# A change to a kernel

A Trainium2 kernel in raw Bass. Each change is traced through the code before it is run; then its result is given, and at the end why.

## The inputs

From the reference program:

~~~python
kernel_name = 'mk_gnn_preln_d4_gnn_r32_d9e126'
~~~

The reference program's inputs, by name, type and shape:

~~~text
x: float32 [3125, 16]
src: int32 [100000]
dst: int32 [100000]
edge_attr_16: float32 [100000, 16]
edge_type_8: int32 [100000]
edge_weight: float32 [100000]
L0_gnn_edge_emb: float32 [8, 256]
L0_gnn_w_ih: float32 [48, 16]
L0_gnn_w_hh: float32 [48, 16]
L0_gnn_b_ih: float32 [48]
L0_gnn_b_hh: float32 [48]
L1_gnn_W_msg: float32 [16, 256]
L1_gnn_b_msg: float32 [256]
L1_gnn_W_attn: float32 [16, 256]
L1_gnn_b_attn: float32 [256]
L2_gnn_w0: float32 [16, 128]
L2_gnn_b0: float32 [128]
L2_gnn_w1: float32 [128, 128]
L2_gnn_b1: float32 [128]
L2_gnn_w2: float32 [128, 128]
L2_gnn_b2: float32 [128]
L2_gnn_w3: float32 [128, 16]
L2_gnn_b3: float32 [16]
L3_gnn_W1: float32 [64, 32]
L3_gnn_b1: float32 [64]
L3_gnn_W2: float32 [16, 64]
L3_gnn_b2: float32 [16]
~~~

## The kernel

This version passes the check below. Parts that the changes do not touch are left out, as marked.

~~~python
from contextlib import ExitStack
import concourse.bass as bass
from concourse import mybir
ALU = mybir.AluOpType
ACT = mybir.ActivationFunctionType
AX = mybir.AxisListType
F32 = mybir.dt.float32
I32 = mybir.dt.int32
BF16 = mybir.dt.bfloat16
FP16 = mybir.dt.float16
P = 128
N, E, D = 3125, 100000, 16
NB = -(-N // P)
NP = NB * P
# ... lines 15 to 17 left out
SC = EC // NS
TB = 8
NT = -(-2 * ((E + NB * (2 * P - 1)) // (2 * P)) // (2 * TB)) * 2 * TB
# ... lines 21 to 28 left out
KP = len(PARTS) * K17
BT = 8
NT2 = -(-(E // P + NB * NB) // (2 * BT)) * 2 * BT
SLOTS2 = NT2 * P
WIDTH_SLOTS = 32
# ... lines 34 to 39 left out
    def sb(name, shape, dt=F32):
        return ctx.enter_context(nc.sbuf_tensor(f"{stage}_{name}", shape, dt))
    def ps(name, shape, dt=F32):
        return ctx.enter_context(nc.psum_tensor(f"{stage}_{name}", shape, dt))
    def sem(name):
        made = nc.alloc_semaphore(f"{stage}_{name}")
        ctx.callback(PAST.append, made)
        return made
# ... lines 48 to 54 left out
def record_keys(nc, a, m):
    with ExitStack() as ctx:
        sb, ps, sem = makers(nc, ctx, "rec")
# ... lines 58 to 73 left out
        def _(sp):
# ... lines 75 to 88 left out
            sp.dma_start(whole, hole[:, None, :].to_broadcast([P, NT // 32, 32 * REC])).then_inc(holes_s, 16)
            sp.dma_start(m.slots2[0:SLOTS2, :].rearrange("(p c n) k -> p c (n k)", p=P, n=64),
                         hole2[:, :, :].rearrange("p n k -> p (n k)")[:, None, :].to_broadcast([P, NT2 // 64, 128])).then_inc(holes_s, 16)
# ... lines 92 to 103 left out
        def _(dve):
# ... lines 105 to 118 left out
            nc.vector.tensor_single_scalar(tmp2_i[:, :], dst_i[:, :], P - 1, ALU.bitwise_and).then_inc(mid, 1)
# ... lines 120 to 128 left out
            nc.vector.tensor_single_scalar(tmp2_i[:, :], src_i[:, :], P - 1, ALU.bitwise_and).then_inc(mid, 1)
# ... lines 130 to 134 left out
            nc.vector.scalar_tensor_tensor(edges[:, :, FIELDS + TIX], src_i[:, :], 8.0, typ_i[:, :], ALU.mult, ALU.add).then_inc(rec, 1)
# ... lines 136 to 154 left out
        def _(act):
            for c in range(4):
                act.wait_ge(feat_in, 16 * (c + 1))
                nc.scalar.copy(edges[:, c * SC:(c + 1) * SC, 0:D],
                               feat[:, :].rearrange("p (c d) -> p c d", d=D)).then_inc(feat_free, 1)
def histogram(nc, m):
    with ExitStack() as ctx:
        sb, ps, sem = makers(nc, ctx, "hist")
        hot_lo, hot_slo = sb("hot_lo", [EP, 2, NS, P], BF16), sb("hot_slo", [EP, 2, NS, P], BF16)
        hot_hi, hot_shi = sb("hot_hi", [EP, 2, NS, NB], BF16), sb("hot_shi", [EP, 2, NS, NB], BF16)
        by_dst, by_src, small = ps("by_dst", [NB, NS * P]), ps("by_src", [NB, P]), ps("small", [P, 512])
# ... lines 166 to 172 stand in the diff
        used_d = [sem("used_d0"), sem("used_d1")]
        used_s = [sem("used_s0"), sem("used_s1")]
        counted, step, mm, root_s = sem("counted"), sem("step"), sem("mm"), sem("root_s")
        block = ctx.enter_context(nc.Block())
        def column(t, s):
            return t[:, :].rearrange("p (j s) -> p j s", j=NS)[:, :, bass.ds(s, 1)]
        def one_hots(eng, lo, hi, lo_f, hi_f, s, h):
            eng.tensor_tensor(lo[:, h], column(lo_f, s).to_broadcast([EP, NS, P]),
                              m.iota_row[0:EP, None, :].to_broadcast([EP, NS, P]), ALU.is_equal)
            return eng.tensor_tensor(hi[:, h], column(hi_f, s).to_broadcast([EP, NS, NB]),
                                     m.iota_row[0:EP, None, 0:NB].to_broadcast([EP, NS, NB]), ALU.is_equal)
        @block.vector
        def _(dve):
# ... lines 186 to 197 left out
            nc.vector.tensor_tensor_scan(incl[:, :], one[:, :], tot[:, :], 0.0, ALU.mult, ALU.add).then_inc(step, 1)
            nc.vector.tensor_tensor(deg[:, :], tot[:, :], by_src[:, :], ALU.add).then_inc(step, 1)
# ... lines 200 to 204 left out
            nc.vector.tensor_scalar(tiles[:, :], tiles_i[:, 1:2], 2.0, None, ALU.mult).then_inc(step, 1)
# ... lines 206 to 210 left out
            nc.vector.scalar_tensor_tensor(m.first[:, 0, :], start[:, 0:1].to_broadcast([NB, P]), float(P), incl[:, :],
                                           ALU.mult, ALU.add).then_inc(step, 1)
# ... lines 213 to 215 left out
            nc.vector.tensor_scalar(past[:, :], m.iota_tiles[0:NB, :], start[:, 1:2], None, ALU.is_ge).then_inc(step, 1)
            dve.wait_ge(step, 16)
            nc.vector.scalar_tensor_tensor(m.blk_hot[:, :], m.iota_tiles[0:NB, :], start[:, 0:1], past[:, :], ALU.is_ge,
                                           ALU.subtract)
            dve.wait_ge(mm, 2)
            h = NT // 2
            nc.vector.tensor_scalar(blk_f[:, :].rearrange("o (a t) -> o a t", a=2), blk_ps[:, :, 0:h], float(NB - 1), None,
# ... lines 223 to 229 stand in the diff
        @block.scalar
        def _(act):
            act.wait_ge(step, 19)
            nc.scalar.activation(m.dis[:, :], root[:, :], ACT.Sqrt).then_inc(root_s, 1)
        @block.tensor
        def _(pe):
            for ap in (by_dst[:, :], by_src[:, :]):
                nc.tensor.matmul(ap, m.zero_row[0:1, 0:NB], m.zero_row[0:1, 0:ap.shape[1]], start=True, stop=True,
                                 skip_group_check=True)
            for h in range(2):
                pe.sem_inc(used_d[h], 1)
                pe.sem_inc(used_s[h], 1)
            with pe.Fori(0, SC // 2) as i:
                for h in range(2):
                    pe.wait_ge(hot_d[h], i + 1)
                    for j in range(NS):
                        last = nc.tensor.matmul(by_dst[:, j * P:(j + 1) * P], hot_hi[:, h, j, :], hot_lo[:, h, j, :],
                                                start=False, stop=True, skip_group_check=True)
                    last.then_inc(used_d[h], 1)
                    pe.wait_ge(hot_s[h], i + 1)
                    for j in range(NS):
                        last = nc.tensor.matmul(by_src[:, :], hot_shi[:, h, j, :], hot_slo[:, h, j, :],
                                                start=False, stop=True, skip_group_check=True)
# ... lines 253 to 256 left out
            pe.sem_inc(counted, 1)
            pe.wait_ge(step, 8)
            nc.tensor.matmul(small[0:NB, 0:1], m.above[0:NB, 0:NB], tiles[:, :], start=True, stop=True)
            nc.tensor.matmul(small[:, 64:64 + NB], deg[:, :], m.ident[0:NB, 0:NB], start=True, stop=True).then_inc(mm, 1)
# ... lines 261 to 265 left out
def rank_and_scatter(nc, m):
    with ExitStack() as ctx:
        sb, ps, sem = makers(nc, ctx, "rank")
        pair = lambda n: [sem(n + "0"), sem(n + "1")]
# ... lines 270 to 285 left out
        turns = SC // 2
# ... lines 287 to 290 left out
        def _(sp):
            with sp.Fori(0, turns) as i:
                for h in range(2):
                    sp.wait_ge(row_used[h], i + 1)
                    sp.dma_start(key_row[:, h], key_rows[bass.ds(2 * i + h, 1)].to_broadcast([EP, NS, EP])).then_inc(row_in[h], 16)
                    sp.dma_start(hi_row[:, h], hi_rows[bass.ds(2 * i + h, 1)].to_broadcast([NB, NS, EP])).then_inc(row_in[h], 16)
        @block.vector
        def _(dve):
            for h in range(2):
                dve.sem_inc(row_used[h], 1)
# ... lines 301 to 310 left out
            def place(i, h):
# ... lines 312 to 318 left out
                nc.vector.tensor_tensor(picked[:, :, :], found[h][:, :, :], hot_lo[:, h], ALU.mult).then_inc(chain, 1)
# ... lines 320 to 326 left out
                nc.vector.tensor_single_scalar(pos[:, 2, :], pos[:, 0, :], P - 1, ALU.bitwise_and).then_inc(chain, 1)
# ... lines 328 to 340 left out
        def _(act):
            act.wait_ge(seeded, 1)
            with act.Fori(0, turns) as i:
                for h in range(2):
                    s = 2 * i + h
                    act.wait_ge(counted[1 - h], i + 1 + h)
                    nc.scalar.copy(next_sb[:, h], next_ps[:, :]).then_inc(state[h], 1)
                    act.wait_ge(sent[h], i * 64 + 16)
                    nc.scalar.copy(staged[:, h], edges[:, :, bass.ds(s, 1), :].rearrange("p j o k -> p j (o k)")).then_inc(rec_in[h], 1)
        @block.tensor
        def _(pe):
            nc.tensor.matmul(next_ps[:, :], m.ident[0:NB, 0:NB], m.first[:, :, :].rearrange("p j l -> p (j l)"),
                             start=True, stop=True, skip_group_check=True).then_inc(seeded, 1)
# ... lines 354 to 384 left out
        sb, ps, sem = makers(nc, ctx, "wts")
        zeroed, loaded, marks, step, all_in, spread = sem("zeroed"), sem("loaded"), sem("marks"), sem("step"), sem("all_in"), sem("spread")
# ... lines 387 to 451 left out
def unpack(nc, m):
    with ExitStack() as ctx:
        sb, ps, sem = makers(nc, ctx, "un")
# ... lines 455 to 458 left out
        kept, step, part_s, turned_s, out_s = sem("kept"), sem("step"), sem("part_s"), sem("turned_s"), sem("out_s")
# ... lines 460 to 464 left out
        def _(sp):
            def turn(q, h):
# ... lines 467 to 472 left out
        def _(dve):
            nc.vector.tensor_copy(m.ident_bf[:, :], m.ident[:, :]).then_inc(step, 1)
            def turn(q, h):
# ... lines 476 to 490 left out
        def _(pe):
            pe.wait_ge(step, 1)
            def turn(q, h):
# ... lines 494 to 501 left out
        def _(act):
            def turn(q, h):
# ... lines 504 to 517 left out
        sb, ps, sem = makers(nc, ctx, "seg")
# ... lines 519 to 523 left out
        near, flags, saved, reread, back_s, step = sem("near"), sem("flags"), sem("saved"), sem("reread"), sem("back_s"), sem("step")
# ... lines 525 to 574 left out
def bucket_order(nc, m):
    part = NT // 8
    turns, wide = NT // 32, 32 * NB
    with ExitStack() as ctx:
        sb, ps, sem = makers(nc, ctx, "bo")
        src_i, hi_i, lo_i = (sb(n, [P, NT], I32) for n in ("src_i", "hi_i", "lo_i"))
        real, hi, hot = sb("real", [P, NT]), sb("hi", [P, NT]), sb("hot", [P, NT, NB], BF16)
# ... lines 582 to 589 left out
        rec_s, row_s, kept = sem("rec_s"), sem("row_s"), sem("kept")
# ... lines 591 to 663 left out
        def _(pe):
# ... lines 665 to 679 left out
            for c in range(8):
                for d in range(c + 1):
                    mask = later if d == c else ones
                    nc.tensor.matmul(base_ps[:, c * NB:(c + 1) * NB], mask[0:part, 0:part], cnt[:, d, :], start=d == 0, stop=False,
                                     skip_group_check=True)
                if c == 0:
# ... lines 686 to 688 left out
                    nc.tensor.matmul(small[:, 3 * NB:4 * NB], ones_f[:, :], tiles[:, :], start=True, stop=True,
                                     skip_group_check=True).then_inc(sums_s, 1)
# ... lines 691 to 721 left out
def bucket_table(nc, m):
    with ExitStack() as ctx:
        sb, ps, sem = makers(nc, ctx, "bt")
        iota, past = sb("iota", [NB, NT2]), sb("past", [NB, 2, NT2], BF16)
        mark, mark_bf, row = sb("mark", [NB, 1]), sb("mark_bf", [NB, 1], BF16), sb("row", [1, NB * NB])
# ... lines 727 to 729 left out
        iota_s, mark_s, past_s, used, step, saved, row_in, ended = map(sem, names)
# ... lines 731 to 778 left out
def adjacency(nc, m):
    total = NT2 // BT
    with ExitStack() as ctx:
        sb, ps, sem = makers(nc, ctx, "adj")
        rec, fld = sb("rec", [P, NT2, 2]), sb("fld", [P, 5, NT2])
        part, rest = sb("part", [P, NT2], BF16), sb("rest", [P, NT2])
        iota16, zeros = sb("iota16", [P, P], FP16), sb("zeros", [P, 512])
        now = sb("now", [P, 2, 5, BT])
        hot, heavy = sb("hot", [P, 2, BT, P], BF16), sb("heavy", [P, 2, BT, 3, P], BF16)
        whole = sb("whole", [P, GROUPS, 512])
        sums = ps("sums", [P, 8 * 512])
        names = ("rec_in", "step", "now_s", "hot_s", "done", "evac", "copied", "cleared")
        rec_in, step, now_s, hot_s, done, evac, copied, cleared = map(sem, names)
# ... lines 792 to 807 left out
        def _(dve):
# ... lines 809 to 825 left out
            def turn(q, h):
                n = 2 * q + h
                wait(dve, done, (n - 1) * BT)
                nc.vector.tensor_copy(now[:, h, :, :], fld[:, :, bass.ds(n * BT, BT)]).then_inc(now_s, 1)
# ... lines 830 to 839 left out
        def _(act):
            act.wait_ge(cleared, 1)
            def strip(s):
                _, until = nc.values_load_multi_w_load_instructions(m.marks[0:1, bass.ds(s, 1), :].rearrange("o s k -> o (s k)"),
                                                                    engines=[mybir.EngineType.Activation], min_val=0, max_val=NT2)
                for k in range(GROUPS):
# ... lines 846 to 848 left out
                    nc.scalar.copy(whole[:, k, :], sums[:, k * 512:(k + 1) * 512]).then_inc(copied, 1)
                    act.wait_ge(copied, GROUPS * s + k + 1)
                    nc.scalar.copy(sums[:, k * 512:(k + 1) * 512], zeros[:, :]).then_inc(evac, 1 if k < GROUPS - 1 else 2)
# ... lines 852 to 855 left out
        def _(pe):
            clear(nc, m, sums[:, :]).then_inc(evac, 8)
            def turn(q, h):
                n = 2 * q + h
                _, at = nc.values_load_multi_w_load_instructions(
                    m.table[0:1, bass.ds(n * BT, BT), :].rearrange("o t k -> o (t k)"), engines=[mybir.EngineType.PE], min_val=0,
                    max_val=(WIDTH_SLOTS - 1) * P)
# ... lines 863 to 875 left out
def normalise(nc, m, stage):
    with ExitStack() as ctx:
        sb, ps, sem = makers(nc, ctx, stage)
        mean, var, sq, eps = sb("mean", [P, NB]), sb("var", [P, NB]), sb("sq", [P, NB, D]), sb("eps", [P, 1])
        step, var_s, root_s = sem("step"), sem("var_s"), sem("root_s")
# ... lines 881 to 883 left out
        def _(dve):
# ... lines 885 to 887 left out
            nc.vector.tensor_scalar(mean[:, :], mean[:, :], 1.0 / D, None, ALU.mult).then_inc(step, 1)
            dve.wait_ge(step, 2)
            nc.vector.tensor_tensor(m.h[:, :, :], m.x[:, :, :], mean[:, :, None].to_broadcast(wide), ALU.subtract).then_inc(step, 1)
            dve.wait_ge(step, 3)
            nc.vector.tensor_tensor(sq[:, :, :], m.h[:, :, :], m.h[:, :, :], ALU.mult).then_inc(step, 1)
# ... lines 893 to 897 left out
            nc.vector.tensor_tensor(m.h[:, :, :], m.h[:, :, :], var[:, :, None].to_broadcast(wide), ALU.mult).then_inc(step, 1)
# ... lines 899 to 904 left out
def type_table(nc, m):
    with ExitStack() as ctx:
        sb, ps, sem = makers(nc, ctx, "typ")
# ... lines 908 to 916 left out
        def _(act):
            act.wait_ge(one, 1)
            act.wait_ge(turned_s, 1)
            nc.scalar.copy(m.ht[0:D, :], turned[:, :]).then_inc(rows_s, 1)
# ... lines 921 to 923 left out
    with ExitStack() as ctx:
        sb, ps, sem = makers(nc, ctx, "tab")
# ... lines 926 to 929 left out
        def _(pe):
            for b in range(NB):
                last = nc.tensor.matmul(table[:, b * P:(b + 1) * P], m.ht[0:D, b * P:(b + 1) * P], m.emb[:, :], start=True,
                                        stop=True, skip_group_check=True)
            last.then_inc(made, 1)
        @block.scalar
        def _(act):
            act.wait_ge(made, 1)
            nc.scalar.copy(prod[:, :], table[:, :]).then_inc(out_s, 1)
# ... lines 939 to 942 left out
                         prod[:, :].rearrange("q (b c) -> q b c", b=NB)).then_inc(saved, 16)
            sp.wait_ge(saved, 16)
def slot_field(m, t0, n, k):
    return m.fields[:, bass.ds(t0, n), k]
# ... lines 947 to 954 stand in the diff
        w = min(512, cols - c)
        last = nc.tensor.matmul(ap[:, c:c + w], m.zero_row[0:1, 0:rows], m.zero_row[0:1, 0:w], start=True, stop=True,
                                skip_group_check=True)
    return last
def aggregate_typed(nc, m):
    with ExitStack() as ctx:
        sb, ps, sem = makers(nc, ctx, "at")
        pair = lambda n: [sem(n + "0"), sem(n + "1")]
        idx, hot = sb("idx", [P, 2, TB], I32), sb("hot", [P, 2, TB, P])
        ring, extra = sb("ring", [P, 2, TB, D]), sb("extra", [P, 2, TB, 2])
        sums = ps("sums", [P, 512])
        idx_s, hot_s, used = pair("idx_s"), pair("hot_s"), pair("used")
        gathered = [pair("gathered0"), pair("gathered1")]
# ... lines 968 to 970 left out
        def _(dve):
            with dve.Fori(0, IT) as i:
                for h in range(2):
                    t0 = (2 * i + h) * TB
                    dve.wait_ge(used[h], i + 1)
                    nc.vector.tensor_copy(idx[:, h, :], slot_field(m, t0, TB, TIX)).then_inc(idx_s[h], 1)
                    nc.vector.tensor_copy(extra[:, h, :, 0], slot_field(m, t0, TB, WGT))
                    nc.vector.tensor_tensor(hot[:, h], slot_field(m, t0, TB, LO)[:, :, None].to_broadcast([P, TB, P]),
                                            m.iota_row[:, None, :].to_broadcast([P, TB, P]), ALU.is_equal).then_inc(hot_s[h], 1)
            for h in range(2):
                dve.wait_ge(used[h], IT + 1)
            nc.vector.tensor_copy(m.sums[:, :, :], sums[:, 0:NB * 20].rearrange("q (b c) -> q b c", b=NB)).then_inc(done, 1)
        @block.gpsimd
        def _(pool):
            with pool.Fori(0, IT) as i:
                for h in range(2):
                    pool.wait_ge(idx_s[h], i + 1)
                    pool.sem_inc(m.pool_passed, 1)
                    for j in range(TB):
                        pool.indirect_dma_start(ring[:, h, j, :], None, m.typed,
                                                bass.IndirectOffsetOnAxis(ap=idx[:, h, j:j + 1], axis=0)
                                                ).then_inc(gathered[h][j // (TB // 2)], 16)
        @block.tensor
        def _(pe):
            clear(nc, m, sums[:, :])
            for h in range(2):
                pe.sem_inc(used[h], 1)
            with pe.Fori(0, IT) as i:
                for h in range(2):
                    t0 = (2 * i + h) * TB
                    pe.wait_ge(hot_s[h], i + 1)
# ... lines 1002 to 1008 stand in the diff
                                                stop=True, skip_group_check=True)
                    last.then_inc(used[h], 1)
def gru(nc, m):
    with ExitStack() as ctx:
        sb, ps, sem = makers(nc, ctx, "gru")
# ... lines 1014 to 1018 left out
        def _(pe):
            for b in range(NB):
                last = nc.tensor.transpose(turned[:, b * P:(b + 1) * P], m.sums[:, b, 0:D], m.ident[:, :])
# ... lines 1022 to 1028 left out
    with ExitStack() as ctx:
        sb, ps, sem = makers(nc, ctx, "gat")
# ... lines 1031 to 1033 left out
        made, act_s, step = sem("made"), sem("act_s"), sem("step")
# ... lines 1035 to 1052 left out
        def _(dve):
            dve.wait_ge(act_s, 1)
            nc.vector.tensor_tensor(hn[:, :, :], rz[:, :, 0:D], gv[:, :, 3 * D:4 * D], ALU.mult).then_inc(step, 1)
# ... lines 1056 to 1060 left out
            nc.vector.tensor_scalar(safe[:, :], m.sums[:, :, D], 2.0, None, ALU.add).then_inc(step, 1)
# ... lines 1062 to 1064 left out
            nc.vector.scalar_tensor_tensor(safe[:, :], safe[:, :], -1.0, pos[:, :], ALU.add, ALU.mult).then_inc(step, 1)
            dve.wait_ge(step, 7)
            nc.vector.tensor_scalar(safe[:, :], safe[:, :], 1.0, None, ALU.add).then_inc(step, 1)
            nc.vector.tensor_tensor(tmp[:, :, :], tmp[:, :, :], rz[:, :, D:2 * D], ALU.mult).then_inc(step, 1)
# ... lines 1069 to 1073 left out
            nc.vector.tensor_tensor(m.dinv[:, :], safe[:, :], pos[:, :], ALU.mult).then_inc(step, 1)
def mt_block(t, b):
    return t[:, b * P:(b + 1) * P]
HB = 4
# ... lines 1078 to 1090 left out
def wait(eng, sem, value):
    if not isinstance(value, int) or value > 0:
        eng.wait_ge(sem, value)
# ... lines 1094 to 1096 left out
def gather(nc, m, pool, table, idx, ring, idx_s, gathered, tiles, turns):
    with pool.Fori(0, turns) as i:
        for h in range(2):
            pool.wait_ge(idx_s, 2 * i + h + 1)
            pool.sem_inc(m.pool_passed, 1)
            for j in range(tiles):
                part = gathered[h][j * len(gathered[h]) // tiles]
                pool.indirect_dma_start(ring[:, h, j, :], None, table,
                                        bass.IndirectOffsetOnAxis(ap=idx[:, h, j:j + 1], axis=0)).then_inc(part, 16)
def attention_rows(nc, m):
    with ExitStack() as ctx:
        sb, ps, sem = makers(nc, ctx, "ar")
        row, rest = sb("row", [P, NB, W40]), sb("rest", [P, NB, D])
        step, saved = sem("step"), sem("saved")
# ... lines 1111 to 1117 left out
        def _(sp):
            sp.wait_ge(step, 4)
            sp.dma_start(m.node40.rearrange("(b q) d -> q b d", q=P), row[:, :, :]).then_inc(saved, 16)
# ... lines 1121 to 1129 left out
def segment_max(nc, m):
    with ExitStack() as ctx:
        sb, ps, sem = makers(nc, ctx, "mx")
        idx, ring = sb("idx", [P, 2, HB], I32), sb("ring", [P, 2, HB, W40])
        src_t, src_w = sb("src_t", [3 * D, 2, 512], BF16), sb("src_w", [P, 2, 512])
        feat, far, hot = sb("feat", [KP, 2, 512], BF16), sb("far", [P, 2, 512]), sb("hot", [P, 2, HB, P])
# ... lines 1136 to 1139 left out
        names = ("idx_s", "src_s", "src_t_s", "wide_s", "src_w_s", "net_s", "logit_s", "run_s", "back_s", "run_e_s", "hot_s",
                 "best_s", "kept", "cleared", "held")
        (idx_s, src_s, src_t_s, wide_s, src_w_s, net_s, logit_s, run_s, back_s, run_e_s, hot_s, best_s, kept, cleared,
         held) = map(sem, names)
# ... lines 1144 to 1146 left out
        def _(sp):
            far_rows = m.far_row.rearrange("(c n) -> c n", n=512)
            feats = m.feat_t.rearrange("k (c n) -> k c n", n=512)
            def load(q, h):
                n = 2 * q + h
                wait(sp, run_s, n - 1)
                sp.dma_start(far[:, h], far_rows[bass.ds(n, 1)].to_broadcast([P, 512])).then_inc(loaded[h], 16)
                sp.dma_start(feat[:, h], feats[:, bass.ds(n, 1), :].rearrange("k o n -> k (o n)")).then_inc(loaded[h], 16)
            batches(sp, HT, 3, 1, load)
        @block.gpsimd
        def _(pool):
            gather(nc, m, pool, m.node40, idx, ring, idx_s, gathered, HB, HT // 2)
        @block.vector
        def _(dve):
            def indices(n, h):
                nc.vector.tensor_copy(idx[:, h, :], slot_field(m, n * HB, HB, SRC)).then_inc(idx_s, 1)
# ... lines 1163 to 1169 stand in the diff
            def turn(q, h):
                n = 2 * q + h
                if inside(n + 2):
                    dve.wait_ge(held, n + 1)
# ... lines 1174 to 1177 left out
                nc.vector.tensor_tensor(logit[:, :, :], net[:, :, :], src_w[:, :, :], ALU.mult).then_inc(logit_s, 1)
# ... lines 1179 to 1184 left out
                one_hot(nc, m, LOE, n, hot[:, h]).then_inc(hot_s, 1)
                if inside(n - 1):
                    keep(n - 1)
            nc.vector.memset(m.top[:, :, :], 0.0).then_inc(cleared, 1)
            dve.wait_ge(cleared, 1)
# ... lines 1190 to 1194 left out
        def _(act):
            def sources(q, h):
                n = 2 * q + h
                act.wait_ge(src_s, n + 1)
                nc.scalar.copy(src_t[:, h], src_ps[:, :]).then_inc(src_t_s, 1)
                nc.scalar.copy(m.held[:, bass.ds(n * HB, HB), :], ring[:, h, :, 0:D]).then_inc(held, 1)
            def widened(n):
                act.wait_ge(wide_s, n + 1)
                wait(act, logit_s, n)
                nc.scalar.copy(src_w[:, :, :], wide[:, :, :]).then_inc(src_w_s, 1)
            def turn(q, h):
# ... lines 1206 to 1209 left out
                for k in range(2):
                    act.wait_ge(back_s, 2 * n + k + 1)
                    nc.scalar.copy(run_e[:, h, 2 * k:2 * k + 2, :], back[k][:, :, :]).then_inc(run_e_s, 1)
# ... lines 1213 to 1216 left out
        def _(pe):
            def sources(q, h):
                n = 2 * q + h
                pe.wait_ge(gathered[h][0], (q + 1) * 16 * HB)
                wait(pe, src_t_s, n)
                pe.sem_inc(m.pe_passed, 1)
# ... lines 1223 to 1237 left out
            def turn(q, h):
# ... lines 1239 to 1251 left out
                wait(pe, kept, 2 * n)
# ... lines 1253 to 1260 left out
            batches(pe, HT, 1, 1, turn)
def split_top(nc, m):
    with ExitStack() as ctx:
        sb, ps, sem = makers(nc, ctx, "spt")
        step = sem("step")
# ... lines 1266 to 1275 left out
def soft_sums(nc, m):
    turns, sets = NT // 2, 3
    with ExitStack() as ctx:
        sb, ps, sem = makers(nc, ctx, "sm")
        feat, low = sb("feat", [KP, 2, 512], BF16), sb("low", [P, 2, 512], FP16)
        hot_t, hot = sb("hot_t", [P, 2, 512], BF16), sb("hot", [P, 2, HB, P])
# ... lines 1282 to 1293 stand in the diff
            low_rows = m.low_row.rearrange("(c n) -> c n", n=512)
            feats = m.feat_t.rearrange("k (c n) -> k c n", n=512)
            for n in range(HT):
                h = n % 2
                if n >= 2:
                    sp.wait_ge(net_s, 2 * n - 2)
                    sp.wait_ge(hot_t_s, n - 1)
                sp.dma_start(low[:, h], low_rows[n:n + 1].to_broadcast([P, 512])).then_inc(loaded[h], 16)
                sp.dma_start(feat[:, h], feats[:, n, :]).then_inc(loaded[h], 16)
                if n == 1:
                    sp.dma_start(rec2[:, :, :], m.rec2_dram).then_inc(order_in, 16)
                    sp.dma_start(row2[:, :], m.row2_dram).then_inc(order_in, 16)
        @block.gpsimd
        def _(pool):
            pool.wait_ge(order_in, 32)
            for t in range(NT):
                pool.indirect_dma_start(m.slots2, bass.IndirectOffsetOnAxis(ap=row2[:, t:t + 1], axis=0),
                                        rec2[:, t, :], None).then_inc(ordered, 16)
            pool.wait_ge(ordered, 16 * NT)
# ... lines 1313 to 1315 left out
        def _(dve):
# ... lines 1317 to 1322 left out
            def spread_hot(n):
                if n >= 2:
                    dve.wait_ge(sums_s, 2 * n - 2)
                one_hot(nc, m, LO, n, hot[:, n % 2]).then_inc(hot_s, 1)
            def enter(r):
                k = r % sets
                src = m.held[:, 2 * r:2 * r + 2, :][:, :, :, None].to_broadcast([P, 2, D, D])
                dve.wait_ge(net_s, r + 1)
                nc.vector.tensor_tensor(four(net_a[k][:, :, :]), four(net_a[k][:, :, :]), src, ALU.mult).then_inc(arg_s, 1)
                nc.vector.tensor_tensor(four(net_m[k][:, :, :]), four(net_m[k][:, :, :]), src, ALU.mult).then_inc(mess_s, 1)
            def weigh(r):
# ... lines 1334 to 1350 stand in the diff
            enter(1)
            weigh(0)
            for r in range(turns):
                if r % 2 == 0 and r + 2 < turns:
                    far_hot(r // 2 + 1)
                if r + 2 < turns:
# ... lines 1357 to 1375 stand in the diff
                    pe.wait_ge(loaded[h], (n // 2 + 1) * 32)
                if r >= sets:
                    pe.wait_ge(both_s, r - sets + 1)
                for j in range(2):
                    c = (2 * (r % 2) + j) * P
                    f = feat[:, h, c:c + P]
                    nc.tensor.matmul(net_a[k][:, j, :], f, m.w6[:, 256:512], start=j == 0, stop=False, skip_group_check=True)
                    last = nc.tensor.matmul(net_m[k][:, j, :], f, m.w6[:, 0:256], start=True, stop=True, skip_group_check=True)
                last.then_inc(net_s, 1)
            def top(r):
                n, k, h = r // 2, r % sets, r // 2 % 2
                if r % 8 == 0:
                    values[:] = blocks_of(nc, m, mybir.EngineType.PE, r, 8)
# ... lines 1389 to 1391 left out
                for j in range(2):
                    c = (2 * (r % 2) + j) * P
                    for part in range(3):
                        last = nc.tensor.matmul(net_a[k][:, j, :], hot_t[:, h, c:c + P],
                                                m.top3[:, bass.ds(values[r % 8], 1), part, :].rearrange("q o c -> q (o c)"),
                                                start=False, stop=part == 2, skip_group_check=True)
                last.then_inc(tops_s, 1)
            def spread(r):
# ... lines 1400 to 1412 stand in the diff
            top(0)
            top(1)
            spread(0)
            for r in range(turns):
                if r + 3 < turns:
                    network(r + 3)
                if r + 2 < turns:
                    top(r + 2)
                if r + 1 < turns:
                    spread(r + 1)
def attend(nc, m):
    with ExitStack() as ctx:
        sb, ps, sem = makers(nc, ctx, "att")
        none, total = sb("none", [P, NB, 256]), sb("total", [P, NB, D])
        step = sem("step")
        den, num = m.acc[:, :, 0:256], m.acc[:, :, 256:512]
        block = ctx.enter_context(nc.Block())
        @block.vector
        def _(dve):
# ... lines 1432 to 1437 left out
            nc.vector.tensor_tensor(none[:, :, :], none[:, :, :], num, ALU.mult).then_inc(step, 1)
# ... lines 1439 to 1442 left out
def convolve(nc, m, stage, layer, width):
    with ExitStack() as ctx:
        sb, ps, sem = makers(nc, ctx, stage)
        sums = ps("sums", [width, NP])
# ... lines 1447 to 1453 left out
        def _(dve):
            dve.wait_ge(made, 1)
            nc.vector.tensor_tensor(m.agg[0:width, :], sums[:, :], m.dinv_row[0:width, :], ALU.mult).then_inc(done, 1)
        @block.tensor
        def _(pe):
            for b in range(NB):
                nc.tensor.matmul(sums[:, b * P:(b + 1) * P], m.g[:, b, 0:width], m.twice[:, :], start=b % 4 == 0, stop=False,
                                 skip_group_check=True)
# ... lines 1462 to 1470 left out
            pe.sem_inc(made, 1)
def dense(nc, m, stage, k):
    with ExitStack() as ctx:
        sb, ps, sem = makers(nc, ctx, stage)
# ... lines 1475 to 1487 left out
def project(nc, m, stage, k, width, activate):
    with ExitStack() as ctx:
        sb, ps, sem = makers(nc, ctx, stage)
# ... lines 1491 to 1498 left out
        def _(pe):
            if activate:
                pe.wait_ge(ready, 1)
            for b in range(NB):
                last = nc.tensor.matmul(out[:, b, :], m.hidden[:, b * P:(b + 1) * P], m.conv_w[k][:, :], start=True, stop=True,
                                        skip_group_check=True)
            last.then_inc(made, 1)
        @block.vector
        def _(dve):
            dve.wait_ge(made, 1)
            nc.vector.tensor_tensor(m.g[:, :, 0:width], out[:, :, :], m.dinv[:, :, None].to_broadcast([P, NB, width]),
                                    ALU.mult).then_inc(scaled, 1)
# ... lines 1511 to 1516 left out
        sb, ps, sem = makers(nc, ctx, "clo")
# ... lines 1518 to 1536 left out
        sb, ps, sem = makers(nc, ctx, "nf")
# ... lines 1538 to 1556 left out
        sb, ps, sem = makers(nc, ctx, "shr")
        wide, rest = sb("wide", [P, NB, HW]), sb("rest", [P, NB, HW])
        filled, step, saved = sem("filled"), sem("step"), sem("saved")
# ... lines 1560 to 1573 left out
def sheaf_messages(nc, m):
    total = NT // TB
    with ExitStack() as ctx:
        sb, ps, sem = makers(nc, ctx, "sh")
        idx, ring, low = sb("idx", [P, 2, TB], I32), sb("ring", [P, 2, TB, HW]), sb("low", [P, 2, TB * P], FP16)
        hot, hot_t = sb("hot", [P, 2, TB, P], BF16), sb("hot_t", [P, TB * P], BF16)
# ... lines 1580 to 1584 left out
        v_ps, sums = ps("v_ps", [P, TB, 2 * D]), ps("sums", [P, 512])
# ... lines 1586 to 1588 left out
        (idx_s, hot_t_s, hot_s, xd_s, ends_s, et_s, ends_t_s, hp_s, hid_s, v_s, vec_s, norm_s, root_s, three_s,
         kept_s, used, chain) = map(sem, names)
# ... lines 1591 to 1597 left out
        def _(sp):
            low_rows = m.low_row.rearrange("(c n) -> c n", n=TB * P)
            def load(q, h):
                n = 2 * q + h
                wait(sp, hot_t_s, n - 1)
                sp.dma_start(low[:, h], low_rows[bass.ds(n, 1)].to_broadcast([P, TB * P])).then_inc(loaded[h], 16)
            batches(sp, total, 3, 1, load)
        @block.vector
        def _(dve):
# ... lines 1607 to 1613 left out
            def spread_hots(n, h):
                wait(dve, used, n - 1)
                nc.vector.tensor_tensor(hot[:, h], slot_field(m, n * TB, TB, LO)[:, :, None].to_broadcast([P, TB, P]),
                                        m.iota_row[:, None, :].to_broadcast([P, TB, P]), ALU.is_equal).then_inc(hot_s, 1)
            def gather_ends(q, h):
# ... lines 1619 to 1625 left out
                nc.vector.tensor_tensor(coef[:, h, :], xd[:, :, D], coef[:, h, :], ALU.mult).then_inc(vec_s, 1)
                if inside(n + 2, total):
                    indices(n + 2, h)
            def turn(q, h):
# ... lines 1630 to 1678 left out
            nc.vector.tensor_tensor(m.h[:, :, :], m.h[:, :, :], sums[:, 0:NB * D].rearrange("q (b d) -> q b d", d=D), ALU.add).then_inc(norm_s, 1)
        @block.scalar
        def _(act):
            def network(n):
                act.wait_ge(et_s, n + 1)
                nc.scalar.copy(ends_t[:, :], et_ps[:, :]).then_inc(ends_t_s, 1)
# ... lines 1685 to 1688 left out
            def turn(q, h):
# ... lines 1690 to 1695 left out
                nc.scalar.copy(m.parts[:, bass.ds(n * TB, TB), :], three[:, h, :, 0, :]).then_inc(kept_s, 1)
            network(0)
            batches(act, total, 1, 1, turn)
        @block.tensor
        def _(pe):
            clear(nc, m, sums[:, :])
            def far_ends(q, h):
                n = 2 * q + h
# ... lines 1704 to 1710 stand in the diff
                                                    m.wide3[:, bass.ds(b, 1), part, :].rearrange("q o c -> q (o c)"), start=part == 0,
                                                    stop=part == 2, skip_group_check=True)
                last.then_inc(xd_s, 1)
            def turned_ends(n, h):
                pe.wait_ge(ends_s, n + 1)
                pe.sem_inc(m.pe_passed, 1)
# ... lines 1717 to 1723 left out
            def vectors(n, half):
# ... lines 1725 to 1727 left out
                for j in range(half * TB // 2, (half + 1) * TB // 2):
                    last = nc.tensor.matmul(v_ps[:, j, :], hid[:, j * P:(j + 1) * P], m.mlp2[:, :], start=True, stop=True,
                                            skip_group_check=True)
                last.then_inc(v_s, 1)
            def spread(n, h):
# ... lines 1733 to 1739 stand in the diff
                                                    three[:, h, j, 1, part * D:(part + 1) * D], start=False, stop=True,
                                                    skip_group_check=True)
                last.then_inc(used, 1)
            def turn(q, h):
# ... lines 1744 to 1763 left out
def to_sources(nc, m):
    with ExitStack() as outer:
        _, ps, _ = makers(nc, outer, "src")
        sums = ps("sums", [3 * D, NP])
        with ExitStack() as ctx:
            sb, _, sem = makers(nc, ctx, "srl")
            wide, hot = sb("wide", [P, N], FP16), sb("hot", [P, 2, N], BF16)
# ... lines 1771 to 1778 left out
            def _(dve):
                dve.wait_ge(iota_s, 1)
                def turn(q, h):
                    t = 2 * q + h
                    wait(dve, used, t - 1)
                    nc.vector.tensor_scalar(hot[:, h, :], wide[:, :], slot_field(m, t, 1, SRCC), None, ALU.is_equal).then_inc(hot_s, 1)
                batches(dve, NT, 3, 1, turn)
            @block.scalar
            def _(act):
                def turn(q, h):
                    n = 2 * q + h
                    wait(act, used, (n - 1) * TB)
                    nc.scalar.copy(ring[:, h], m.parts[:, bass.ds(n * TB, TB), :]).then_inc(ring_s, 1)
# ... lines 1792 to 1806 left out
        with ExitStack() as ctx:
# ... lines 1808 to 1813 left out
            def _(act):
                nc.scalar.copy(total[:, :], sums[:, :]).then_inc(copied, 1)
# ... lines 1816 to 1835 left out
        sb, ps, sem = makers(nc, ctx, "fin")
# ... lines 1837 to 1852 left out
def build(nc, a, out):
    PAST.clear()
# ... lines 1855 to 1866 left out
    m.row2_dram = nc.dram_tensor("row2_dram", [P, NT], I32).ap()
    m.dinv_dram = dram("dinv_dram", [NP])
    with ExitStack() as ctx:
        def on(scope):
            return lambda name, shape, dt=F32: scope.enter_context(nc.sbuf_tensor(name, shape, dt))
        sb = on(ctx)
        m.pool_passed, m.pe_passed = ctx.enter_context(nc.semaphore("pool_passed")), ctx.enter_context(nc.semaphore("pe_passed"))
        m.fields = sb("fields", [P, NT, NF])
        m.ident_bf, m.widen, m.w6 = sb("ident_bf", [P, P], BF16), sb("widen", [3 * D, 256], BF16), sb("w6", [KP, 512], BF16)
# ... lines 1876 to 1882 stand in the diff
        m.emb = sb("emb", [D, 8 * D])
        m.gru_i, m.gru_h = sb("gru_i", [D + 1, 4 * D]), sb("gru_h", [D + 1, 4 * D])
        shapes = [(D, P), (P, P), (P, P), (P, D)]
        m.conv_w = [sb(f"conv_w{k}", list(s)) for k, s in enumerate(shapes)]
        m.conv_b = [sb(f"conv_b{k}", [s[1], 1]) for k, s in enumerate(shapes)]
# ... lines 1888 to 1969 left out
~~~

## The check

Each version is built for the chip and then run in the instruction-level simulator with its race detector on. The run must end, and the outputs must be finite and agree with the reference within bounds. A version can fail by a data race, a semaphore race, a deadlock, NaN or inf, wrong values, a read of memory that it has not written, or a refusal by the build. The simulator fills memory that was never written with NaN and refuses most reads of bytes that still belong to an earlier tile. The race detector takes semaphore waits and drains, with what follows from them, as order. Queue order serves between TensorE's matmuls and transposes, except in the row-tile case below; on another engine it does not order a compute instruction's write after an earlier compute instruction's read, whatever the distance. It also counts as data races, when nothing orders them, two engines on one PSUM bank and 32-partition quadrant, reads included; two matmuls from different row tiles of one tiling mode into one bank and quadrant; and two Pool instructions in which different Q7 cores both read or both write the same 16 partitions, the cores being counted from each operand's start partition. A wait on an engine's compute instruction covers its earlier compute instructions. Most reads of SBUF or PSUM bytes last written under another tensor's name are refused, padding included.

## Change 1, to the kernel above

~~~diff
--- before.py
+++ after.py
@@ -166,7 +166,9 @@
         blk_ps = ps("blk_ps", [1, 2, 512])
         cnt, tot, incl, one = sb("cnt", [NB, NS, P]), sb("tot", [NB, P]), sb("incl", [NB, P]), sb("one", [NB, P])
         tiles_i, tiles, start = sb("tiles_i", [NB, 2], I32), sb("tiles", [NB, 1]), sb("start", [NB, 2])
-        deg, past, blk_f = sb("deg", [NB, P]), sb("past", [NB, NT]), sb("blk_f", [1, NT])
+        deg = sb("deg", [NB, P])
+        past, blk_f = sb("past", [NB, NT]), sb("blk_f", [1, NT])
+        turn, turn_i, side_s = sb("turn", [1, 3, NT // 2]), sb("turn_i", [1, NT // 2], I32), sem("side_s")
         root = sb("root", [P, NB])
         hot_d = [sem("hot_d0"), sem("hot_d1")]
         hot_s = [sem("hot_s0"), sem("hot_s1")]
@@ -223,7 +225,20 @@
                                     ALU.min).then_inc(step, 1)
             dve.wait_ge(step, 17)
             nc.vector.tensor_copy(m.pair[:, :], blk_f[:, :].rearrange("o (t a) -> o t a", a=2)[:, :, 0])
-            nc.vector.tensor_copy(m.blk[:, :], blk_f[:, :]).then_inc(step, 1)
+            dve.sem_inc(step, 1)
+            pairs = blk_f[:, :].rearrange("o (t a) -> o t a", a=2)[:, :, 0]
+            nc.vector.memset(turn[:, 0:1, :], 0.0).then_inc(side_s, 1)
+            nc.vector.memset(turn[:, 1:2, :], 1.0).then_inc(side_s, 1)
+            dve.wait_ge(side_s, 2)
+            nc.vector.tensor_tensor(turn[:, 0, 1:NT // 2], pairs[:, 1:NT // 2], pairs[:, 0:NT // 2 - 1], ALU.not_equal).then_inc(side_s, 1)
+            dve.wait_ge(side_s, 3)
+            nc.vector.tensor_tensor_scan(turn[:, 2, :], turn[:, 1, :], turn[:, 0, :], 0.0, ALU.mult, ALU.add).then_inc(side_s, 1)
+            dve.wait_ge(side_s, 4)
+            nc.vector.tensor_copy(turn_i[:, :], turn[:, 2, :]).then_inc(side_s, 1)
+            dve.wait_ge(side_s, 5)
+            nc.vector.tensor_single_scalar(turn_i[:, :], turn_i[:, :], 1, ALU.bitwise_and).then_inc(side_s, 1)
+            dve.wait_ge(side_s, 6)
+            nc.vector.tensor_scalar(m.side[:, :], turn_i[:, :], 512.0, None, ALU.mult).then_inc(side_s, 1)
             nc.vector.tensor_scalar(root[:, :], small[:, 64:64 + NB], 1e-5, None, ALU.max).then_inc(step, 1)
             dve.wait_ge(root_s, 1)
             nc.vector.reciprocal(m.dis[:, :], m.dis[:, :]).then_inc(step, 1)
@@ -947,8 +962,11 @@
 def blocks_of(nc, m, engine, pair, n):
     _, values = nc.values_load_multi_w_load_instructions(m.pair[0:1, pair:pair + n], engines=[engine], min_val=0, max_val=NB - 1)
     return values
+def sides_of(nc, m, engine, pair, n):
+    _, values = nc.values_load_multi_w_load_instructions(m.side[0:1, pair:pair + n], engines=[engine], min_val=0, max_val=512)
+    return values
 def block_of(m, eng, t):
-    return eng.value_load(m.blk[0:1, bass.ds(t, 1)], min_val=0, max_val=NB - 1)
+    return eng.value_load(m.pair[0:1, bass.ds(t, 1)], min_val=0, max_val=NB - 1)
 def clear(nc, m, ap):
     rows, cols = ap.shape
     for c in range(0, cols, 512):
@@ -1002,7 +1020,7 @@
                     for j in range(TB):
                         if j % (TB // 2) == 0:
                             pe.wait_ge(gathered[h][j // (TB // 2)], (i + 1) * 16 * (TB // 2))
-                        b = block_of(m, pe, t0 + j)
+                        b = block_of(m, pe, (2 * i + h) * (TB // 2) + j // 2)
                         nc.tensor.matmul(sums[:, bass.ds(b * 20, D)], hot[:, h, j, :], ring[:, h, j, :], start=False, stop=True,
                                          skip_group_check=True)
                         last = nc.tensor.matmul(sums[:, bass.ds(b * 20 + D, 1)], hot[:, h, j, :], extra[:, h, j, 0:1], start=False,
@@ -1163,7 +1181,7 @@
             def keep(n):
                 dve.wait_ge(best_s, n + 1)
                 for k in range(2):
-                    b = block_of(m, dve, n * HB + 2 * k)
+                    b = block_of(m, dve, 2 * n + k)
                     row = m.top[:, bass.ds(b, 1), :].rearrange("q o c -> q (o c)")
                     wait(dve, kept, 2 * n + k)
                     nc.vector.tensor_tensor(row, row, best[:, k, :], ALU.subtract).then_inc(kept, 1)
@@ -1282,12 +1300,12 @@
         both = sb("both", [P, 2, 2, 2, 256])
         rec2, row2 = sb("rec2", [P, NT, 2]), sb("row2", [P, NT], I32)
         net_a, net_m = ([ps(f"{n}{k}", [P, 2, 256]) for k in range(sets)] for n in ("net_a", "net_m"))
-        sums = [ps(f"sums{k}", [P, 512]) for k in range(2)]
+        sums, zeros = ps("sums", [P, 2 * 512]), sb("zeros", [P, 1])
         loaded = [sem("loaded0"), sem("loaded1")]
         names = ("hot_t_s", "hot_s", "net_s", "arg_s", "mess_s", "tops_s", "exp_s", "both_s", "sums_s", "kept", "cleared",
-                 "ordered", "order_in")
+                 "ordered", "order_in", "emptied", "emptied_0")
         (hot_t_s, hot_s, net_s, arg_s, mess_s, tops_s, exp_s, both_s, sums_s, kept, cleared, ordered,
-         order_in) = map(sem, names)
+         order_in, emptied, emptied_0) = map(sem, names)
         block = ctx.enter_context(nc.Block())
         @block.sync
         def _(sp):
@@ -1334,17 +1352,8 @@
                 dve.wait_ge(exp_s, r + 1)
                 dve.wait_ge(mess_s, r + 1)
                 nc.vector.tensor_tensor(both[:, r % 2, :, 1, :], net_m[r % sets][:, :, :], both[:, r % 2, :, 0, :], ALU.mult).then_inc(both_s, 1)
-            values = []
-            def add(r):
-                if r % 8 == 0:
-                    values[:] = blocks_of(nc, m, mybir.EngineType.DVE, r, 8)
-                row = m.acc[:, bass.ds(values[r % 8], 1), :].rearrange("q o c -> q (o c)")
-                dve.wait_ge(sums_s, r + 1)
-                if r:
-                    dve.wait_ge(kept, r)
-                nc.vector.tensor_tensor(row, row, sums[r % 2][:, :], ALU.add).then_inc(kept, 1)
             nc.vector.memset(m.acc[:, :, :], 0.0).then_inc(cleared, 1)
-            dve.wait_ge(cleared, 1)
+            nc.vector.memset(zeros[:, :], 0.0).then_inc(cleared, 1)
             far_hot(0)
             spread_hot(0)
             enter(0)
@@ -1357,19 +1366,37 @@
                     enter(r + 2)
                 if r + 1 < turns:
                     weigh(r + 1)
-                add(r)
                 if r % 2 == 0 and r + 2 < turns:
                     spread_hot(r // 2 + 1)
         @block.scalar
         def _(act):
-            for r in range(turns):
+            values, sides = [], []
+            def weight(r):
                 act.wait_ge(tops_s, r + 1)
                 if r >= 2:
                     act.wait_ge(sums_s, r - 1)
                 nc.scalar.activation(both[:, r % 2, :, 0, :], net_a[r % sets][:, :, :], ACT.Exp).then_inc(exp_s, 1)
+            def keep(r):
+                if r % 8 == 0:
+                    values[:] = blocks_of(nc, m, mybir.EngineType.Activation, r, 8)
+                    sides[:] = sides_of(nc, m, mybir.EngineType.Activation, r, 8)
+                row = m.acc[:, bass.ds(values[r % 8], 1), :].rearrange("q o c -> q (o c)")
+                nc.scalar.copy(sums[:, bass.ds(512 - sides[r % 8], 512)], zeros[:, 0:1].to_broadcast([P, 512])).then_inc(emptied, 1)
+                act.wait_ge(sums_s, r + 1)
+                if r:
+                    act.wait_ge(kept, r)
+                nc.scalar.copy(row, sums[:, bass.ds(sides[r % 8], 512)]).then_inc(kept, 1)
+            act.wait_ge(cleared, 2)
+            act.wait_ge(emptied_0, 1)
+            weight(0)
+            weight(1)
+            for r in range(turns):
+                keep(r)
+                if r + 2 < turns:
+                    weight(r + 2)
         @block.tensor
         def _(pe):
-            values = []
+            values, sides = [], []
             def network(r):
                 n, k, h = r // 2, r % sets, r // 2 % 2
                 if r % 2 == 0:
@@ -1400,13 +1427,18 @@
                 n, h = r // 2, r // 2 % 2
                 if r % 2 == 0:
                     pe.wait_ge(hot_s, n + 1)
+                if r % 8 == 0:
+                    sides[:] = sides_of(nc, m, mybir.EngineType.PE, r, 8)
                 pe.wait_ge(both_s, r + 1)
-                if r >= 2:
-                    pe.wait_ge(kept, r - 1)
+                if r:
+                    pe.wait_ge(kept, r)
+                    pe.wait_ge(emptied, r)
                 for j in range(2):
-                    last = nc.tensor.matmul(sums[r % 2][:, :], hot[:, h, 2 * (r % 2) + j, :],
-                                            both[:, r % 2, j].rearrange("q a c -> q (a c)"), start=j == 0, stop=j == 1)
+                    last = nc.tensor.matmul(sums[:, bass.ds(sides[r % 8], 512)], hot[:, h, 2 * (r % 2) + j, :],
+                                            both[:, r % 2, j].rearrange("q a c -> q (a c)"), start=False, stop=True,
+                                            skip_group_check=True)
                 last.then_inc(sums_s, 1)
+            clear(nc, m, sums[:, :]).then_inc(emptied_0, 1)
             network(0)
             network(1)
             network(2)
@@ -1704,7 +1736,7 @@
                 pe.wait_ge(hot_t_s, n + 1)
                 wait(pe, vec_s, n)
                 for k in range(TB // 2):
-                    b = block_of(m, pe, n * TB + 2 * k)
+                    b = block_of(m, pe, n * (TB // 2) + k)
                     for j in (2 * k, 2 * k + 1):
                         for part in range(3):
                             last = nc.tensor.matmul(xd[:, j, :], hot_t[:, j * P:(j + 1) * P],
@@ -1733,7 +1765,7 @@
                 pe.wait_ge(hot_s, n + 1)
                 pe.wait_ge(three_s, n + 1)
                 for k in range(TB // 2):
-                    b = block_of(m, pe, n * TB + 2 * k)
+                    b = block_of(m, pe, n * (TB // 2) + k)
                     for j in (2 * k, 2 * k + 1):
                         for part in range(3):
                             last = nc.tensor.matmul(sums[:, bass.ds(b * D, D)], hot[:, h, j, :],
@@ -1876,7 +1908,7 @@
         m.ident, m.below, m.above = (sb(n, [P, P]) for n in ("ident", "below", "above"))
         m.iota_row, m.iota_col = sb("iota_row", [P, P]), sb("iota_col", [P, 1])
         m.zero_row = sb("zero_row", [1, 512])
-        m.blk, m.pair = sb("blk", [1, NT], I32), sb("pair", [1, NT // 2], I32)
+        m.pair, m.side = sb("pair", [1, NT // 2], I32), sb("side", [1, NT // 2], I32)
         m.ends = sb("ends", [NB, NB])
         m.dis, m.dinv = sb("dis", [P, NB]), sb("dinv", [P, NB])
         m.x, m.h = sb("x", [P, NB, D]), sb("h", [P, NB, D])
~~~

### Trace

1. The hunks, in order.
 - histogram buffers: `deg` is split onto its own line; `turn` [1,3,NT/2], `turn_i` and semaphore `side_s` are added.
 - histogram body: the copy into `m.blk` becomes `dve.sem_inc(step, 1)`; a chain computes `m.side`, which is 0 or 512 per tile pair.
 - helpers: `sides_of` is added; `block_of` reads `m.pair`.
 - aggregate_typed, segment_max and two sheaf places: the index to `block_of` becomes a pair index.
 - soft_sums buffers: two `sums` tensors become one of 2*512 columns; `zeros` [P,1], `emptied` and `emptied_0` are added.
 - soft_sums vector: `add` is removed, with its waits on `sums_s`, `kept` and `cleared`; a memset of `zeros` is added.
 - soft_sums scalar: `weight` and `keep` are interleaved; `keep` zeroes one half of `sums` and copies the other to an `m.acc` row.
 - soft_sums PE: `spread` accumulates with start=False into the half that `sides` names; `clear` runs first.
 - build: `m.blk` becomes `m.side`.

2. Sizes. (100000 + 25*255)//256 = 415, doubled 830, rounded up to a multiple of 16: NT = 832. So there are 416 pairs, `turns` = 416 and NT//2 = 416. `sums` takes 2 banks; `net_a` and `net_m` take 3 each at 2*256 fp32, one bank apiece. The total is 8 banks, which fits.

3. Does `step` still reach 19? `dve.wait_ge(step, 17)`, then `sem_inc` gives 18, and the `root` write gives 19, which the scalar engine awaits for `root`. The sequencer increment may fire before the copy into `m.pair` ends, but the waiter at 19 needs `root`, whose own increment is the nineteenth. The count holds.

4. Is the side chain ordered? The two memsets hit different rows of `turn` and make `side_s` 2; the not_equal waits 2 and makes 3; the scan waits 3 and makes 4; the int copy waits 4 and makes 5; the AND waits 5 and makes 6; the multiply waits 6. Column 0 of row 0 keeps its memset 0. The result is the parity of block changes, times 512. Every byte is written before its read, and 512 lies within `max_val=512`.

5. Pair indices. aggregate_typed: t0 + j = (2i+h)*8 + j, and halved that is (2i+h)*4 + j//2, as written. segment_max: n*4 + 2k halved is 2n + k. sheaf: n*8 + 2k halved is n*4 + k. `m.pair` takes every second entry of `blk_f`, so these agree where both tiles of a pair share a block, which the paired `tiles` scaling by 2.0 arranges.

6. Does accumulation with start=False work in PSUM? `clear` issues start=True matmuls of zeros over both banks, all 128 partitions and 512 columns, which leaves the written-bits set. The Trainium skill's PSUM page says ScalarE writes neither set nor clear those bits, so a scalar-written zero is added onto. `keep` overwrites an `m.acc` row with the running sum; the last pair of a block leaves the full sum. The values come out right if order holds.

7. Order of PE against the scalar engine. At r, PE waits `kept` >= r and `emptied` >= r, so `keep(r-1)` has read its half and zeroed the other. While PE runs `spread(r)` on half side[r], `keep(r)` zeroes 512 - side[r], a different bank. Its read waits `sums_s` >= r+1. At r = 0, `emptied_0` orders the zeroing after `clear`, and `cleared` >= 2 covers `zeros` and `m.acc`. No bank conflict between the two engines appears.

8. Deadlock? At r = 0 the scalar engine does weight(0), weight(1), then the zeroing, and waits `sums_s` >= 1. PE spread(0) needs `both_s` 1, which DVE gives after `exp_s` 1. Then `keep(0)` raises `kept` to 1; weight(2) needs `tops_s` 3, issued in PE's iteration 0 before spread(1). For weight(3), top(3) sits in PE iteration 1, behind spread(1), which needs `kept` 1 and `emptied` 1, both already given. The chain moves. At the end, `keep(415)` waits `sums_s` 416, which spread(415) gives.

9. Order within the scalar engine. On a block change at r, side[r] differs from side[r-1], so 512 - side[r] = side[r-1]. The queue then reads:
 - keep(r-1): `nc.scalar.copy(row, sums[:, bass.ds(sides[r % 8], 512)]).then_inc(kept, 1)`, reading half side[r-1] and raising `kept` to r;
 - weight(r+1): waits `tops_s` >= r+2 and `sums_s` >= r;
 - keep(r): `nc.scalar.copy(sums[:, bass.ds(512 - sides[r % 8], 512)], zeros...)`, writing the same half;
 - only afterwards `act.wait_ge(kept, r)`.
 Does anything before the zeroing order it after the read? The check counts no queue order for a write after an earlier read on this engine, so a wait must carry it.

10. Test the waits of weight(r+1) for r = 16, a plausible change since a block averages about 16 pairs. `sums_s` >= 16 means spread(15) finished; spread(15) waited `kept` >= 15, so it covers keep(14), while the read in question raises `kept` to 16. `tops_s` >= 18 means top(17), in PE iteration 15, issued before spread(16) and after spread(15); again only `kept` >= 15. If top(17) also follows `arg_s` (its waits are left out), that is DVE's enter(17) in iteration 15, after weigh(15), which waits `exp_s` >= 16: weight(15), queued ahead of keep(14). Neither path reaches keep(15)'s read.

11. Could the register loads close it? They run only where r % 8 == 0 and carry no printed wait on `kept`; with 25 blocks, changes fall at other residues too. adjacency, which has the same read-then-zero shape, puts `act.wait_ge(copied, GROUPS * s + k + 1)` between its two copies. Here the matching wait comes one instruction too late. The suspicion stands.

12. Other places. The `m.acc` row write after the previous row write waits `kept` >= r. `both` reuse in weight(r) waits `sums_s` >= r-1, so its PE reader is done. DVE no longer touches `m.acc` after its memset.

13. Weighing. Numbers, banks and progress hold. The fault met is the zeroing of a PSUM half that the same engine's preceding `m.acc` copy may still be reading, at each block change. No wait orders it on any schedule, so the detector is expected to report a data race.

Verdict before the run: it fails with a data race (chance of passing: 8 in 100).

### Result

The version failed with a data race.

~~~text
RaceCondition: Single-core race (core 0)
WRITE(sm_sums) without proper synchronization with prior op WRITE(sm_sums) which is Activation instruction #1768, but this WRITE is only synchronized with Activation instructions through #1766.
Prior Instruction I-10752 : ACT TensorCopy out=[dt.float32@sm_sums_set:R[Activation_tmp_10759][[1024, 128], [1, 512]]] in=[dt.float32@sm_zeros_set:[[1, 128], [0, 512]]]  update:S[sm_emptied]++1
Current Instruction I-10776 : ACT TensorCopy out=[dt.float32@sm_sums_set:R[Activation_tmp_10783][[1024, 128], [1, 512]]] in=[dt.float32@sm_zeros_set:[[1, 128], [0, 512]]]  update:S[sm_emptied]++1
~~~

## Trying a fix

Steps 9 to 11 found this late wait. The message shows its write-after-write face: a zeroing in `sm_sums`, order reaching #1766, before zeroing #1768. That is successive `keep` calls on one half, within one block. `kept` >= r, raised after the previous zeroing, must precede the next.

~~~diff
--- before.py
+++ after.py
@@ -1382,8 +1382,8 @@
                     sides[:] = sides_of(nc, m, mybir.EngineType.Activation, r, 8)
                 row = m.acc[:, bass.ds(values[r % 8], 1), :].rearrange("q o c -> q (o c)")
+                if r:
+                    act.wait_ge(kept, r)
                 nc.scalar.copy(sums[:, bass.ds(512 - sides[r % 8], 512)], zeros[:, 0:1].to_broadcast([P, 512])).then_inc(emptied, 1)
                 act.wait_ge(sums_s, r + 1)
-                if r:
-                    act.wait_ge(kept, r)
                 nc.scalar.copy(row, sums[:, bass.ds(sides[r % 8], 512)]).then_inc(kept, 1)
             act.wait_ge(cleared, 2)
~~~

The wait on `kept` >= r follows `keep(r-1)`'s row copy, so it covers that copy's read of the half and the zeroing queued before it. It still guards the `m.acc` row write. The awaited copy is earlier in the same queue, so no cycle arises; counts and space stay unchanged. The remaining risk is a second fault in a later stage, such as the sheaf loops with their new pair indices, which this run may not have reached. Chance of passing: 88 in 100.

The patched version passed the check.

The run confirms that the moved wait clears the race and that no later stage fails; the patched version was not run on a chip. It is a cure: one wait orders both the earlier zeroing and the earlier read at a block change, though the latter order was not tested alone.

## Why change 1 failed

The message supplies the rule: queue order does not order two scalar writes. By the check's text a wait on the row copy also covers the zeroing before it. Before the change the scalar engine did no zeroing in this stage: start=True overwrote `sums[r % 2]`. For the named pair only the checker objects: both store the same zeros, and PE does not target that half between them. The read-then-zero pair was not run on a chip.

The trace in hindsight. Steps 9 and 10 found the right gap: the zeroing precedes every wait that covers the previous `keep`, and coverage stops at keep(r-2). The pair was not the one that the message names. Step 13's "The fault met is the zeroing of a PSUM half that the same engine's preceding `m.acc` copy may still be reading, at each block change" is false of this run: the message names two zeroings, which share a half when the block does not change. No step compared them; step 12 set only the `m.acc` row write against an earlier scalar write, and checked `both` only against its PE reader.

The read pair of step 9 is a second gap, not named by the message; the patched version closes it with the same moved `kept` wait. Step 10 leaned partly on left-out lines.

To carry over. When a loop on an engine other than TensorE rewrites the same bytes in later turns, compare each write with the earlier turns' writes as well as their reads, for equal and for changed offsets, and find for each pair a wait or a drain that orders the later write after the earlier access.
